# Conditioned transformer stack with three attention layers, MLPs and expert output head

A Trainium2 kernel in Tile, and a series of changes to it. Each change is traced through the code, then its result is given.

The kernel keeps the activations of 8 batches of 256 tokens resident in SBUF as 16 tiles `x0` to `x15` and takes them through four layers, with most weights loaded into the single-slot pools `wqkvp`, `wop` and `wbigp`. Each attention layer calls `project` one batch ahead: GpSimd and VectorE normalise rows, TensorE transposes and multiplies them into PSUM tiles tagged "mm", and VectorE or ScalarE evacuate those tiles. `attend` runs `softmax` for head i and `weighted` for head i - `lag`, with the normalised probabilities held in tiles `p` between the two. The MLP layers work on four token tiles at a time, and their down products accumulate in four PSUM tiles tagged "out". Tile derives every semaphore from the recorded reads and writes, and a tag's slot passes on only when the earlier tile's readers are done.

## The inputs

The reference program's inputs, by name, type and shape:

~~~text
x: float32 [8, 256, 512]
pos_BxS: int32 [8, 256]
cond_2048: float32 [8, 512]
mask_1x1xSxS_ff0: float32 [1, 1, 256, 256]
L0_cond_ln1_w: float32 [512]
L0_cond_ln1_tw: float32 [512, 512]
L0_cond_ln2_w: float32 [512]
L0_cond_ln2_tw: float32 [512, 512]
L0_cond_Wq: float32 [512, 512]
L0_cond_Wk: float32 [64, 512]
L0_cond_Wv: float32 [64, 512]
L0_cond_Wo: float32 [512, 512]
L0_cond_Wg: float32 [2048, 512]
L0_cond_Wu: float32 [2048, 512]
L0_cond_Wd: float32 [512, 2048]
L1_cond_Wqkv: float32 [1536, 512]
L1_cond_q_bias: float32 [512]
L1_cond_v_bias: float32 [512]
L1_cond_scale_mul_log: float32 [1, 16, 1, 1]
L1_cond_Wproj: float32 [512, 512]
L1_cond_bproj: float32 [512]
L1_cond_Wada: float32 [3072, 512]
L1_cond_bada: float32 [3072]
L1_cond_Wfc1: float32 [2048, 512]
L1_cond_bfc1: float32 [2048]
L1_cond_Wfc2: float32 [512, 2048]
L1_cond_bfc2: float32 [512]
L2_cond_W_ada: float32 [1024, 512]
L2_cond_b_ada: float32 [1024]
L2_cond_Wq: float32 [512, 512]
L2_cond_Wkd: float32 [128, 512]
L2_cond_Wku: float32 [128, 128]
L2_cond_Wvu: float32 [128, 128]
L2_cond_Wo: float32 [512, 512]
L3_cond_W1: float32 [8, 64, 256]
L3_cond_b1: float32 [8, 256]
L3_cond_W2: float32 [8, 256, 64]
L3_cond_b2: float32 [8, 64]
L3_cond_emb_W: float32 [512, 1024]
L3_cond_emb_b: float32 [1024]
L3_cond_ln_g: float32 [512]
L3_cond_ln_b: float32 [512]
L3_cond_out_W: float32 [512, 512]
L3_cond_out_b: float32 [512]
~~~

## The kernel

This version passes the check below.

~~~python
import math
from contextlib import ExitStack
import numpy as np
import concourse.bacc as bacc
import concourse.bass as bass
import concourse.tile as tile
from concourse import mybir
from concourse.bass_utils import run_bass_kernel_spmd
from concourse.masks import make_identity
F32 = mybir.dt.float32
I32 = mybir.dt.int32
AF = mybir.ActivationFunctionType
ALU = mybir.AluOpType
AX = mybir.AxisListType
PSUM = bass.MemoryType.PSUM
P = 128
B, S, D = 8, 256, 512
NT = B * S // P
TB = S // P
KC = D // P
BIG = 3.0e38
BUFS = {"mm": 3}
MASKED = -1.0e30
VEC = {}
_at = 0
for _name, _n in (
    ("ln1_w", 4), ("ln2_w", 4), ("bscale", 8), ("bshift", 8), ("bfc1", 16), ("b_ada", 8),
    ("emb_b", 8), ("ln_g", 4), ("ln_b", 4), ("b1", 16),
):
    VEC[_name] = (_at, _n)
    _at += _n
N_VEC = _at
ROWS = ("q_bias", "v_bias", "bproj", "bfc2", "b2", "out_b", "bgamma1", "bgamma2")
def _bits(v, lsb):
    return math.floor(v / 2.0**lsb) * 2.0**lsb
PERIOD = 4096 * 2 * math.pi
HIGH, _rest = [], PERIOD
for _lsb in (8, 1, -6, -13, -20):
    HIGH.append(_bits(_rest, _lsb))
    _rest -= HIGH[-1]
HIGH.append(_rest)
LOW, _rest = [], 2 * math.pi
for _lsb in (-9, -21):
    LOW.append(_bits(_rest, _lsb))
    _rest -= LOW[-1]
LOW.append(_rest)
ROUND = 1.5 * 2.0**23
PI_BELOW = 3.1415925
def constants():
    f32 = np.float32
    inv_freq = (f32(1.0) / f32(10000.0) ** (np.arange(0, 64, 2, dtype=f32) / f32(64))).astype(f32)
    freqs = (f32(1.0) / f32(10000.0) ** (np.arange(0, 32, 2, dtype=f32) / f32(32))).astype(f32)
    ang = np.arange(S, dtype=f32)[:, None] * freqs[None, :]
    cos = np.cos(ang.astype(np.float64)).astype(f32)
    sin = np.sin(ang.astype(np.float64)).astype(f32)
    rope = np.stack([np.concatenate([cos, cos], 1), np.concatenate([-sin, sin], 1)], 1)
    rope = rope.reshape(TB, P, 2, 32).transpose(1, 0, 2, 3)
    i, k = np.arange(S)[:, None], np.arange(S)[None, :]
    hidden = ((np.abs(k - i) > 64) & (k % 64 != 0)) | (k // P > i // P)
    mask = np.where(hidden, f32(MASKED), f32(0.0))
    mask = np.concatenate([mask[:P, :P], mask[P:, :]], 1)
    return {
        "inv_freq": np.ascontiguousarray(inv_freq[None, :]),
        "rope2": np.ascontiguousarray(rope),
        "mask2": np.ascontiguousarray(mask),
    }
def layout(inputs):
    a = {k: np.asarray(v) for k, v in inputs.items()}
    def t(name):
        return np.ascontiguousarray(a[name].T)
    def col(v):
        return v.reshape(-1, P).T
    def grouped(w):
        return w.reshape(4, 4, 32, D).transpose(1, 0, 2, 3).reshape(D, D)
    bada = a["L1_cond_bada"].reshape(6, D)
    vec = {
        "ln1_w": col(a["L0_cond_ln1_w"]), "ln2_w": col(a["L0_cond_ln2_w"]),
        "bscale": col(bada[2:4]), "bshift": col(bada[4:6]), "bfc1": col(a["L1_cond_bfc1"]),
        "b_ada": col(a["L2_cond_b_ada"]), "emb_b": col(a["L3_cond_emb_b"]),
        "ln_g": col(a["L3_cond_ln_g"]), "ln_b": col(a["L3_cond_ln_b"]), "b1": col(a["L3_cond_b1"]),
    }
    rows = {
        "q_bias": a["L1_cond_q_bias"], "v_bias": a["L1_cond_v_bias"], "bproj": a["L1_cond_bproj"],
        "bfc2": a["L1_cond_bfc2"], "b2": a["L3_cond_b2"].reshape(-1), "out_b": a["L3_cond_out_b"],
        "bgamma1": bada[0], "bgamma2": bada[1],
    }
    return {
        "x": np.ascontiguousarray(a["x"].reshape(B * S, D)),
        "posT": np.ascontiguousarray(a["pos_BxS"].reshape(NT, P).T),
        "condT": np.ascontiguousarray(a["cond_2048"].T),
        "bias": np.ascontiguousarray(a["mask_1x1xSxS_ff0"].reshape(S, S)),
        "vec": np.ascontiguousarray(np.concatenate([vec[k] for k in VEC], 1)),
        "rows": np.ascontiguousarray(np.stack([rows[k] for k in ROWS])),
        "sm_log": np.ascontiguousarray(a["L1_cond_scale_mul_log"].reshape(1, 16)),
        "tw1T": t("L0_cond_ln1_tw"), "tw2T": t("L0_cond_ln2_tw"),
        "wq0T": t("L0_cond_Wq"),
        "wkv0T": np.ascontiguousarray(np.concatenate([a["L0_cond_Wk"], a["L0_cond_Wv"]], 0).T),
        "wo0T": t("L0_cond_Wo"), "wgT": t("L0_cond_Wg"), "wuT": t("L0_cond_Wu"),
        "wdT": t("L0_cond_Wd"),
        "wqkvT": t("L1_cond_Wqkv"), "wprojT": t("L1_cond_Wproj"), "wada1T": t("L1_cond_Wada"),
        "wfc1T": t("L1_cond_Wfc1"), "wfc2T": t("L1_cond_Wfc2"),
        "wada2T": t("L2_cond_W_ada"),
        "wq2T": np.ascontiguousarray(grouped(a["L2_cond_Wq"]).T), "wkdT": t("L2_cond_Wkd"),
        "wkvuT": np.ascontiguousarray(
            np.concatenate([a["L2_cond_Wku"], a["L2_cond_Wvu"]], 0).T
        ),
        "wo2T": grouped(np.ascontiguousarray(a["L2_cond_Wo"].T)),
        "w1": np.ascontiguousarray(
            a["L3_cond_W1"].reshape(4, 2 * 64, 256).transpose(1, 0, 2)
        ),
        "w2": np.ascontiguousarray(
            a["L3_cond_W2"].reshape(8, 2, P, 64).transpose(2, 0, 1, 3)
        ),
        "emb_W": np.ascontiguousarray(a["L3_cond_emb_W"]),
        "out_W": np.ascontiguousarray(a["L3_cond_out_W"]),
    }
class Program:
    def __init__(self, ctx, tc, d, out):
        self.ctx, self.tc, self.nc, self.d, self.out = ctx, tc, tc.nc, d, out
        self.n = 0
    def pool(self, ctx, name, bufs=1, psum=False):
        return ctx.enter_context(
            self.tc.tile_pool(
                name=name, bufs=bufs, reuse_waits="tile", **({"space": PSUM} if psum else {})
            )
        )
    def t(self, pool, shape, tag, bufs=None, dtype=F32):
        self.n += 1
        bufs = bufs or BUFS.get(tag)
        kw = {} if bufs is None else {"bufs": bufs}
        return pool.tile(list(shape), dtype, tag=tag, name=f"{tag}_{self.n}", **kw)
    def setup(self):
        nc, d, ctx = self.nc, self.d, self.ctx
        self.const = self.pool(ctx, "const")
        self.xp = self.pool(ctx, "xp")
        self.wqkvp = self.pool(ctx, "wqkvp")
        self.wop = self.pool(ctx, "wop")
        self.wbigp = self.pool(ctx, "wbigp")
        c = self.const
        self.condT = self.t(c, [P, KC, B], "condT")
        nc.sync.dma_start(self.condT, d["condT"].rearrange("(k p) b -> p k b", p=P))
        self.vec = self.t(c, [P, N_VEC], "vec")
        nc.sync.dma_start(self.vec, d["vec"])
        self.pos = self.t(c, [P, NT], "pos", dtype=I32)
        nc.sync.dma_start(self.pos, d["posT"])
        self.inv_freq = self.t(c, [P, 32], "inv_freq")
        nc.sync.dma_start(self.inv_freq, d["inv_freq"].to_broadcast([P, 32]))
        self.ident = self.t(c, [P, P], "ident")
        make_identity(nc, self.ident)
        self.neg_half = self.t(c, [P, 32], "neg_half")
        nc.gpsimd.memset(self.neg_half, -0.5)
        self.half_pi = self.t(c, [P, 1], "half_pi")
        nc.gpsimd.memset(self.half_pi, math.pi / 2)
        self.x = [self.t(self.xp, [P, D], f"x{i}") for i in range(NT)]
        self.mod0 = self.t(c, [P, 8, B], "mod0")
        self.mod1 = self.t(c, [P, 16, B], "mod1")
        self.mod2 = self.t(c, [P, 8, B], "mod2")
        self.mod3 = self.t(c, [P, 8, B], "mod3")
        self.gammas = self.t(c, [B, 2, D], "gammas")
        self.scondT = self.t(c, [P, KC, B], "scondT")
        nc.scalar.activation(self.scondT, self.condT, AF.Silu)
    def load_x(self, i):
        self.nc.sync.dma_start(self.x[i], self.d["x"][i * P : (i + 1) * P, :])
    def load(self, out, name):
        self.nc.sync.dma_start(out, self.d[name].rearrange("(k p) f -> p k f", p=P))
    def v(self, name):
        at, n = VEC[name]
        return self.vec[:, at : at + n]
    def vb(self, name):
        n = VEC[name][1]
        return self.v(name).unsqueeze(2).to_broadcast([P, n, B])
    def row(self, pool, name):
        t = self.t(pool, [P, D], f"row_{name}")
        i = ROWS.index(name)
        self.nc.sync.dma_start(t, self.d["rows"][i : i + 1, :].to_broadcast([P, D]))
        return t
    def modulation(self, ps, w, at, n, cond):
        m = self.t(ps, [P, D], "mm")
        for c in range(n):
            for k in range(KC):
                self.nc.tensor.matmul(
                    m[:, c * B : (c + 1) * B],
                    w[:, k, at + c * P : at + (c + 1) * P],
                    cond[:, k, :],
                    start=(k == 0),
                    stop=(k == KC - 1),
                )
        return m[:, : n * B].rearrange("p (c b) -> p c b", b=B)
    def ada_01_load(self):
        w = self.t(self.wbigp, [P, KC, 4096], "wbig")
        self.load(w[:, :, 0:512], "tw1T")
        self.load(w[:, :, 512:1024], "tw2T")
        self.ada01 = w
    def ada_0(self, ps):
        nc = self.nc
        m = self.modulation(ps, self.ada01, 0, 8, self.condT)
        at = VEC["ln1_w"][0]
        ln_w = self.vec[:, at : at + 8].unsqueeze(2).to_broadcast([P, 8, B])
        nc.vector.scalar_tensor_tensor(self.mod0, m, 1.0, ln_w, ALU.add, ALU.mult)
    def ada_1_load(self):
        for i in range(3):
            self.nc.sync.dma_start(
                self.ada01[:, :, 1024 * (i + 1) : 1024 * (i + 2)],
                self.d["wada1T"][:, 1024 * i : 1024 * (i + 1)].rearrange("(k p) f -> p k f", p=P),
            )
    def ada_1(self, pool, ps):
        nc = self.nc
        bg = self.t(pool, [B, 2, D], "bgamma", 1)
        i = ROWS.index("bgamma1")
        nc.sync.dma_start(
            bg, self.d["rows"][i : i + 2, :].unsqueeze(0).to_broadcast([B, 2, D])
        )
        for g in range(2):
            m = self.t(ps, [P, D], "mm")
            for k in range(KC):
                nc.tensor.matmul(
                    m[:B, :],
                    self.scondT[:, k, :],
                    self.ada01[:, k, 1024 + g * D : 1024 + (g + 1) * D],
                    start=(k == 0),
                    stop=(k == KC - 1),
                )
            nc.vector.tensor_tensor(self.gammas[:, g, :], m[:B, :], bg[:, g, :], ALU.add)
        m = self.modulation(ps, self.ada01, 2048, 16, self.scondT)
        nc.vector.scalar_tensor_tensor(
            self.mod1[:, 0:8, :], m[:, 0:8, :], 1.0, self.vb("bscale"), ALU.add, ALU.add
        )
        nc.vector.tensor_tensor(self.mod1[:, 8:16, :], m[:, 8:16, :], self.vb("bshift"), ALU.add)
    def ada_23_load(self):
        w = self.t(self.wbigp, [P, KC, 4096], "wbig")
        self.load(w[:, :, 0:1024], "wada2T")
        self.load(w[:, :, 1024:2048], "emb_W")
        self.ada23 = w
    def ada_23(self, ps):
        nc = self.nc
        m = self.modulation(ps, self.ada23, 0, 8, self.condT)
        b = self.vb("b_ada")
        nc.vector.scalar_tensor_tensor(
            self.mod2[:, 0:4, :], m[:, 0:4, :], 1.0, b[:, 0:4, :], ALU.add, ALU.add
        )
        nc.vector.tensor_tensor(self.mod2[:, 4:8, :], m[:, 4:8, :], b[:, 4:8, :], ALU.add)
        m = self.modulation(ps, self.ada23, 1024, 8, self.scondT)
        b = self.vb("emb_b")
        s = self.t(self.const, [P, 8, B], "eo")
        nc.vector.scalar_tensor_tensor(
            s[:, 0:4, :], m[:, 0:4, :], 1.0, b[:, 0:4, :], ALU.add, ALU.add
        )
        nc.vector.tensor_tensor(s[:, 4:8, :], m[:, 4:8, :], b[:, 4:8, :], ALU.add)
        nc.vector.tensor_tensor(self.mod3[:, 0:4, :], s[:, 0:4, :], self.vb("ln_g"), ALU.mult)
        nc.vector.tensor_tensor(self.mod3[:, 4:8, :], s[:, 0:4, :], self.vb("ln_b"), ALU.mult)
        nc.vector.tensor_tensor(
            self.mod3[:, 4:8, :], self.mod3[:, 4:8, :], s[:, 4:8, :], ALU.add
        )
    def normed(self, pool, x, eps, rms=False, bufs=4):
        nc = self.nc
        st = self.t(pool, [P, 6], "st", 4)
        mv = self.t(pool, [P, 2], "mv", 4)
        r = self.t(pool, [P, 1], "r", 4)
        n = self.t(pool, [P, D], "n", bufs)
        nc.vector.bn_stats(st, x)
        nc.vector.bn_aggr(mv, st)
        if rms:
            nc.vector.scalar_tensor_tensor(
                r, mv[:, 0:1], mv[:, 0:1], mv[:, 1:2], ALU.mult, ALU.add
            )
            nc.gpsimd.tensor_scalar(r, r, eps, None, ALU.add)
            nc.gpsimd.tensor_tensor(r, r, self.neg_half[:, 0:1], ALU.pow)
            nc.gpsimd.tensor_scalar(n, x, r, None, ALU.mult)
        else:
            nc.gpsimd.tensor_scalar(r, mv[:, 1:2], eps, None, ALU.add)
            nc.gpsimd.tensor_tensor(r, r, self.neg_half[:, 0:1], ALU.pow)
            nc.gpsimd.tensor_scalar(n, x, mv[:, 0:1], r, ALU.subtract, ALU.mult)
        return n
    def copy(self, i, out, in_, scale=None):
        if i % 2 == 0:
            if scale is None:
                self.nc.vector.tensor_copy(out, in_)
            else:
                self.nc.vector.tensor_scalar(out, in_, scale, None, ALU.mult)
        elif scale is None:
            self.nc.scalar.copy(out, in_)
        else:
            self.nc.scalar.activation(out, in_, AF.Copy, scale=scale)
    def modulated(self, i, out, in_, scale, shift):
        if shift is None:
            self.copy(i, out, in_, scale)
        elif i % 2 == 0:
            self.nc.vector.tensor_scalar(out, in_, scale, shift, ALU.mult, ALU.add)
        else:
            self.nc.scalar.activation(out, in_, AF.Identity, bias=shift, scale=scale)
    def feature_major(self, ps, tag, rows, hT, evacuate):
        per = min(len(rows) * P, 512)
        fit = 512 // per
        for c0 in range(0, KC, fit):
            m = self.t(ps, [P, 512], tag)
            for c in range(fit):
                for j, r in enumerate(rows):
                    self.nc.tensor.transpose(
                        m[:, c * per + j * P : c * per + (j + 1) * P],
                        r[:, (c0 + c) * P : (c0 + c + 1) * P],
                        self.ident,
                    )
            for c in range(fit):
                for b in range(per // S):
                    evacuate(
                        c0 + c + b,
                        hT[:, c0 + c, b * S : (b + 1) * S],
                        m[:, c * per + b * S : c * per + (b + 1) * S],
                        c0 + c,
                        b,
                    )
    def h(self, pool, ps, tag, tiles, eps, mod, scale_at, shift_at, rms=False, bufs=1):
        rows = [self.normed(pool, self.x[i], eps, rms, len(tiles)) for i in tiles]
        hT = self.t(pool, [P, KC, len(tiles) * P], "hT", bufs)
        b0 = tiles[0] // TB
        def evacuate(i, out, in_, c, b):
            scale = mod[:, scale_at + c, b0 + b : b0 + b + 1]
            shift = None if shift_at is None else mod[:, shift_at + c, b0 + b : b0 + b + 1]
            self.modulated(i, out, in_, scale, shift)
        self.feature_major(ps, tag, rows, hT, evacuate)
        return hT
    def product(self, out, lhsT, rhs, n=KC):
        for k in range(n):
            self.nc.tensor.matmul(out, lhsT(k), rhs(k), start=(k == 0), stop=(k == n - 1))
    def rope(self, pool, out, in_, cos, sin, heads, half):
        nc = self.nc
        w = heads * 2 * half
        a = self.t(pool, [P, D], "rope_a", 2)
        b = self.t(pool, [P, D], "rope_b", 2)
        def halves(t):
            return t[:, :w].rearrange("p (h t e) -> p h t e", t=2, e=half)
        def spread(t, s):
            return t[:, s, :].unsqueeze(1).to_broadcast([P, heads, half])
        q, av, bv = halves(in_), halves(a), halves(b)
        for s in range(2):
            nc.vector.tensor_tensor(av[:, :, s, :], q[:, :, s, :], spread(cos, s), ALU.mult)
            nc.vector.tensor_tensor(bv[:, :, s, :], q[:, :, 1 - s, :], spread(sin, s), ALU.mult)
        return a[:, :w], b[:, :w]
    def attend(self, pool, ps, n_heads, hd, scores, value, ctxT, key_tiles=(2, 2), biased=None):
        nc = self.nc
        lag = 2
        per = P // hd
        wide = [n * P for n in key_tiles]
        at = [0, wide[0]]
        total = sum(wide)
        live = {}
        acc = {}
        def softmax(h):
            s = self.t(ps, [P, 512], "sc", 2)
            lhsT, rhs = scores(h)
            for q in range(TB):
                nc.tensor.matmul(
                    s[:, at[q] : at[q] + wide[q]], lhsT(q), rhs(wide[q]), start=True, stop=True
                )
            p = self.t(pool, [P, total], "p", 3)
            low = self.t(pool, [P, TB], "low", 6)
            tot = self.t(pool, [P, TB], "tot", 6)
            inv = self.t(pool, [P, TB], "inv", 6)
            if biased is None:
                nc.vector.tensor_reduce(
                    low, s.rearrange("p (q k) -> p q k", q=TB), AX.X, ALU.max, negate=True
                )
            for q in range(TB):
                cols = slice(at[q], at[q] + wide[q])
                src, sign = s, 1.0
                if biased is not None:
                    nc.vector.tensor_tensor_reduce(
                        p[:, cols], s[:, cols], biased[:, cols], -1.0, BIG, ALU.add, ALU.min,
                        low[:, q : q + 1],
                    )
                    src, sign = p, -1.0
                nc.scalar.activation(
                    p[:, cols], src[:, cols], AF.Exp, bias=low[:, q : q + 1], scale=sign,
                    accum_out=tot[:, q : q + 1],
                )
            nc.vector.reciprocal(inv, tot)
            for q in range(TB):
                cols = slice(at[q], at[q] + wide[q])
                nc.gpsimd.tensor_scalar(p[:, cols], p[:, cols], inv[:, q : q + 1], None, ALU.mult)
            live[h] = p
        def weighted(h):
            p = live.pop(h)
            m = self.t(ps, [P, 512], "pT", 2)
            cols, n = {}, 0
            for k in range(TB):
                for q in range(TB):
                    if k < key_tiles[q]:
                        cols[k, q] = n
                        nc.tensor.transpose(
                            m[:, n : n + P], p[:, at[q] + k * P : at[q] + (k + 1) * P], self.ident
                        )
                        n += P
            pT = self.t(pool, [P, total], "pTs", 2)
            self.copy(h, pT, m[:, :total])
            c, j = divmod(h, per)
            if j == 0:
                acc[c] = self.t(ps, [P, 512], "av", 1)
            o = acc[c][j * hd : (j + 1) * hd, :]
            if key_tiles == (TB,) * TB:
                for k in range(TB):
                    nc.tensor.matmul(
                        o[:, :S], value(h, k), pT[:, k * S : (k + 1) * S],
                        start=(k == 0), stop=(k == TB - 1),
                    )
            else:
                for q in range(TB):
                    for k in range(key_tiles[q]):
                        nc.tensor.matmul(
                            o[:, q * P : (q + 1) * P],
                            value(h, k),
                            pT[:, cols[k, q] : cols[k, q] + P],
                            start=(k == 0),
                            stop=(k == key_tiles[q] - 1),
                        )
            if j == per - 1:
                self.copy(c + 1, ctxT[:, c, :], acc.pop(c)[:, :S])
        for i in range(n_heads + lag):
            if i < n_heads:
                softmax(i)
            if i >= lag:
                weighted(i - lag)
    def angles(self, pool, tmp):
        nc = self.nc
        shape = [P, NT, 32]
        pos = self.t(tmp, [P, NT], "posf")
        nc.vector.tensor_copy(pos, self.pos)
        ang = self.t(tmp, shape, "ang")
        nc.vector.tensor_tensor(
            ang,
            pos.unsqueeze(2).to_broadcast(shape),
            self.inv_freq.unsqueeze(1).to_broadcast(shape),
            ALU.mult,
        )
        def rounded(tag, of, period):
            k = self.t(tmp, shape, tag)
            nc.vector.tensor_scalar(k, of, 1.0 / period, ROUND, ALU.mult, ALU.add)
            nc.vector.tensor_scalar(k, k, ROUND, None, ALU.subtract)
            return k
        def less(out, k, c):
            nc.vector.scalar_tensor_tensor(out, k, -c, ang, ALU.mult, ALU.add)
        high = rounded("high", ang, PERIOD)
        for c in HIGH[:3]:
            less(ang, high, c)
        rest = self.t(tmp, shape, "rest")
        less(rest, high, HIGH[3])
        low = rounded("low_k", rest, 2 * math.pi)
        for k, c in (
            (low, LOW[0]), (high, HIGH[3]), (low, LOW[1]), (high, HIGH[4]), (low, LOW[2]),
            (high, HIGH[5]),
        ):
            less(ang, k, c)
        nc.vector.tensor_scalar(ang, ang, PI_BELOW, -PI_BELOW, ALU.min, ALU.max)
        cos = self.t(pool, [P, NT, 1, 32], "cos0")
        sin = self.t(pool, [P, NT, 2, 32], "sin0")
        nc.scalar.activation(sin[:, :, 1, :], ang, AF.Sin)
        nc.scalar.activation(sin[:, :, 0, :], ang, AF.Sin, scale=-1.0)
        nc.scalar.activation(rest, ang, AF.Abs)
        nc.scalar.activation(cos[:, :, 0, :], rest, AF.Sin, bias=self.half_pi, scale=-1.0)
        return cos, sin
    def layer0_attention(self):
        nc, d = self.nc, self.d
        with ExitStack() as ctx:
            pool = self.pool(ctx, "a0")
            ps = self.pool(ctx, "a0ps", psum=True)
            self.ada_01_load()
            for i in range(TB):
                self.load_x(i)
            w = self.t(self.wqkvp, [P, KC, 1536], "wqkv")
            self.load(w[:, :, 0:512], "wq0T")
            self.load(w[:, :, 512:640], "wkv0T")
            wo = self.t(self.wop, [P, KC, D], "wo")
            self.load(wo, "wo0T")
            for i in range(TB, 2 * TB):
                self.load_x(i)
            self.ada_1_load()
            for i in range(2 * TB, NT):
                self.load_x(i)
            with ExitStack() as tmp:
                cos, sin = self.angles(pool, self.pool(tmp, "ang"))
            self.ada_0(ps)
            def project(b):
                hT = self.h(
                    pool, ps, "mm", [TB * b, TB * b + 1], 1e-6, self.mod0, 0, None, rms=True
                )
                qT = self.t(pool, [P, KC, S], "qT", 2)
                kT = self.t(pool, [P, S], "kT", 2)
                v = self.t(pool, [P, TB, 64], "v", 2)
                for t in range(TB):
                    i = TB * b + t
                    cs = cos[:, i, 0:1, :].to_broadcast([P, 2, 32])
                    sn = sin[:, i, :, :]
                    tok = slice(t * P, (t + 1) * P)
                    q = self.t(ps, [P, 512], "mm")
                    self.product(q, lambda k: hT[:, k, tok], lambda k: w[:, k, 0:512])
                    qa, qb = self.rope(pool, q, q, cs, sn, 8, 32)
                    qr = self.t(pool, [P, D], "qr", 2)
                    nc.gpsimd.tensor_tensor(qr, qa, qb, ALU.add)
                    kv = self.t(ps, [P, 512], "mm")
                    self.product(
                        kv[:, 0:128], lambda k: hT[:, k, tok], lambda k: w[:, k, 512:640]
                    )
                    ka, kb = self.rope(pool, kv, kv, cs, sn, 1, 32)
                    nc.scalar.copy(v[:, t, :], kv[:, 64:128])
                    kr = self.t(pool, [P, 2, 64], "kr", 2)
                    for s in range(2):
                        nc.gpsimd.tensor_tensor(kr[:, s, :], ka, kb, ALU.add)
                    m = self.t(ps, [P, 512], "mm")
                    for c in range(KC):
                        nc.tensor.transpose(
                            m[:, c * P : (c + 1) * P], qr[:, c * P : (c + 1) * P], self.ident
                        )
                    self.copy(
                        t, qT[:, :, tok], m.rearrange("p (c q) -> p c q", c=KC), 0.125
                    )
                    m = self.t(ps, [P, 512], "mm")
                    nc.tensor.transpose(m[:, :P], kr.rearrange("p s e -> p (s e)"), self.ident)
                    self.copy(t + 1, kT[:, tok], m[:, :P])
                return qT, kT, v
            def finish(b, ctxT):
                for t in range(TB):
                    x = self.x[TB * b + t]
                    o = self.t(ps, [P, 512], "mm")
                    self.product(
                        o, lambda k: ctxT[:, k, t * P : (t + 1) * P], lambda k: wo[:, k, :]
                    )
                    nc.vector.tensor_tensor(x, x, o, ALU.add)
            ready = project(0)
            for b in range(B):
                qT, kT, v = ready
                if b + 1 < B:
                    ready = project(b + 1)
                if b == 0:
                    self.ada_1(pool, ps)
                    self.ada_23_load()
                if b == 1:
                    self.ada_23(ps)
                    self.load_big("wgT", "wuT")
                def scores(h):
                    c, j = divmod(h, 2)
                    rows = slice(64 * j, 64 * j + 64)
                    return (
                        lambda q: qT[rows, c, q * P : (q + 1) * P],
                        lambda n: kT[rows, 0:n],
                    )
                ctxT = self.t(pool, [P, KC, S], "ctxT", 2)
                self.attend(pool, ps, 8, 64, scores, lambda h, k: v[:, k, :], ctxT)
                finish(b, ctxT)
    def load_big(self, *names):
        w = self.t(self.wbigp, [P, KC, 4096], "wbig")
        flat = w.rearrange("p k f -> p (k f)")
        views = []
        for i, name in enumerate(names):
            n = self.d[name].shape[0] // P
            view = flat[:, 8192 * i : 8192 * (i + 1)].rearrange("p (k f) -> p k f", k=n)
            self.load(view, name)
            views.append(view)
        self.big = views
    def mlp(self, ctx, pool, ps, chunk, width, unit, down, h, finish):
        nc = self.nc
        n_tiles = chunk
        ahead = h(0)
        for c in range(NT // n_tiles):
            hT = ahead
            outs = [self.t(ps, [P, 512], "out", n_tiles) for _ in range(n_tiles)]
            n = width // P
            def accumulate(i, a):
                for t in range(n_tiles):
                    nc.tensor.matmul(
                        outs[t], a[:, t * P : (t + 1) * P], down[:, i, :],
                        start=(i == 0), stop=(i == n - 1),
                    )
            last = None
            for i in range(n):
                a = unit(hT, i)
                if last is not None:
                    accumulate(i - 1, last)
                last = a
                if i == 1 and c + 1 < NT // n_tiles:
                    ahead = h(c + 1)
            accumulate(n - 1, last)
            for t in range(n_tiles):
                finish(c * n_tiles + t, outs[t])
    def layer0_mlp(self):
        nc = self.nc
        with ExitStack() as ctx:
            pool = self.pool(ctx, "m0")
            ps = self.pool(ctx, "m0ps", psum=True)
            wg, wu = self.big
            wd = self.t(pool, [P, 16, D], "wd")
            self.load(wd, "wdT")
            self.load_layer1()
            def h(c):
                return self.h(
                    pool, ps, "tr", range(4 * c, 4 * c + 4), 1e-6, self.mod0, 4, None, rms=True,
                    bufs=2,
                )
            def unit(hT, i):
                cols = slice(i * P, (i + 1) * P)
                g = self.t(ps, [P, 512], "gu", 3)
                self.product(g, lambda k: wg[:, k, cols], lambda k: hT[:, k, :])
                u = self.t(ps, [P, 512], "gu", 3)
                self.product(u, lambda k: wu[:, k, cols], lambda k: hT[:, k, :])
                s = self.t(pool, [P, 512], "s", 2)
                nc.scalar.activation(s, g, AF.Silu)
                a = self.t(pool, [P, 512], "a", 3)
                nc.vector.tensor_tensor(a, s, u, ALU.mult)
                return a
            def finish(i, o):
                nc.vector.tensor_tensor(self.x[i], self.x[i], o, ALU.add)
            self.mlp(ctx, pool, ps, 4, 2048, unit, wd, h, finish)
    def load_layer1(self):
        self.w1qkv = self.t(self.wqkvp, [P, KC, 1536], "wqkv")
        self.load(self.w1qkv, "wqkvT")
        self.w1o = self.t(self.wop, [P, KC, D], "wo")
        self.load(self.w1o, "wprojT")
    def gamma(self, pool, ps, tag, b, g):
        m = self.t(ps, [P, 512], tag)
        self.nc.tensor.matmul(
            m, self.ident[0:B, b : b + 1].to_broadcast([B, P]), self.gammas[:, g, :],
            start=True, stop=True,
        )
        t = self.t(pool, [P, D], "gamma", 1)
        self.nc.scalar.copy(t, m)
        return t
    def gated(self, pool, x, o, bias, gamma):
        nc = self.nc
        y = self.t(pool, [P, D], "y", 2)
        nc.vector.tensor_tensor(y, o, bias, ALU.add)
        nc.gpsimd.tensor_tensor(y, y, gamma, ALU.mult)
        nc.gpsimd.tensor_tensor(x, x, y, ALU.add)
    def layer1_attention(self):
        nc, d = self.nc, self.d
        with ExitStack() as ctx:
            pool = self.pool(ctx, "a1")
            ps = self.pool(ctx, "a1ps", psum=True)
            w, wo = self.w1qkv, self.w1o
            q_bias = self.row(pool, "q_bias")
            v_bias = self.row(pool, "v_bias")
            bproj = self.row(pool, "bproj")
            bias = self.t(pool, [P, TB * S], "bias")
            nc.sync.dma_start(
                bias.rearrange("p (q k) -> p q k", q=TB),
                d["bias"].rearrange("(q p) k -> p q k", p=P),
            )
            sm = self.t(pool, [P, 16], "sm")
            nc.sync.dma_start(sm, d["sm_log"].to_broadcast([P, 16]))
            nc.vector.tensor_scalar(sm, sm, float(np.log(np.float32(100.0))), None, ALU.min)
            nc.scalar.activation(sm, sm, AF.Exp)
            self.load_big("wfc1T", "wfc2T")
            def heads(t):
                return t.rearrange("p (h e) -> p h e", e=32)
            def project(b):
                hT = self.h(
                    pool, ps, "mm", [TB * b, TB * b + 1], 1e-6, self.mod1, 0, 8
                )
                qT = self.t(pool, [P, KC, S], "qT", 2)
                kT = self.t(pool, [P, KC, S], "kT", 2)
                v = self.t(pool, [P, TB, D], "v", 2)
                for t in range(TB):
                    tok = slice(t * P, (t + 1) * P)
                    def part(i):
                        m = self.t(ps, [P, 512], "mm")
                        self.product(
                            m, lambda k: hT[:, k, tok], lambda k: w[:, k, i * D : (i + 1) * D]
                        )
                        return m
                    ss = self.t(pool, [P, 32], "ss", 2)
                    sq = self.t(pool, [P, D], "sq", 1)
                    q = part(0)
                    qs = self.t(pool, [P, D], "qs", 2)
                    nc.vector.tensor_tensor(qs, q, q_bias, ALU.add)
                    nc.scalar.activation(sq, qs, AF.Square)
                    nc.vector.tensor_reduce(ss[:, 0:16], heads(sq), AX.X, ALU.add)
                    k_ = part(1)
                    ks = self.t(pool, [P, D], "ks", 2)
                    nc.scalar.copy(ks, k_)
                    sq = self.t(pool, [P, D], "sq", 1)
                    nc.scalar.activation(sq, ks, AF.Square)
                    nc.vector.tensor_reduce(ss[:, 16:32], heads(sq), AX.X, ALU.add)
                    nc.gpsimd.tensor_scalar(ss, ss, 1e-24, None, ALU.max)
                    nc.gpsimd.tensor_tensor(ss, ss, self.neg_half, ALU.pow)
                    nc.gpsimd.tensor_tensor(ss[:, 0:16], ss[:, 0:16], sm, ALU.mult)
                    vp = part(2)
                    nc.vector.tensor_tensor(v[:, t, :], vp, v_bias, ALU.add)
                    for y, yT, at in ((qs, qT, 0), (ks, kT, 16)):
                        by = ss[:, at : at + 16].unsqueeze(2).to_broadcast([P, 16, 32])
                        nc.gpsimd.tensor_tensor(heads(y), heads(y), by, ALU.mult)
                        m = self.t(ps, [P, 512], "mm")
                        for c in range(KC):
                            nc.tensor.transpose(
                                m[:, c * P : (c + 1) * P], y[:, c * P : (c + 1) * P], self.ident
                            )
                        self.copy(
                            t + at // 16, yT[:, :, tok], m.rearrange("p (c q) -> p c q", c=KC)
                        )
                return qT, kT, v
            def finish(b, ctxT):
                gamma = self.gamma(pool, ps, "mm", b, 0)
                for t in range(TB):
                    o = self.t(ps, [P, 512], "mm")
                    self.product(
                        o, lambda k: ctxT[:, k, t * P : (t + 1) * P], lambda k: wo[:, k, :]
                    )
                    self.gated(pool, self.x[TB * b + t], o, bproj, gamma)
            ready = project(0)
            for b in range(B):
                qT, kT, v = ready
                if b + 1 < B:
                    ready = project(b + 1)
                def scores(h):
                    c, j = divmod(h, 4)
                    rows = slice(32 * j, 32 * j + 32)
                    return (
                        lambda q: qT[rows, c, q * P : (q + 1) * P],
                        lambda n: kT[rows, c, 0:n],
                    )
                ctxT = self.t(pool, [P, KC, S], "ctxT", 1)
                self.attend(
                    pool, ps, 16, 32, scores, lambda h, k: v[:, k, h * 32 : (h + 1) * 32], ctxT,
                    biased=bias,
                )
                finish(b, ctxT)
    def layer1_mlp(self):
        nc = self.nc
        with ExitStack() as ctx:
            pool = self.pool(ctx, "m1")
            ps = self.pool(ctx, "m1ps", psum=True)
            w1, w2 = self.big
            bfc2 = self.row(pool, "bfc2")
            bfc1 = self.v("bfc1")
            self.load_layer2()
            def h(c):
                return self.h(
                    pool, ps, "tr", range(4 * c, 4 * c + 4), 1e-6, self.mod1, 4, 12, bufs=2
                )
            def unit(hT, i):
                f = self.t(ps, [P, 512], "gu", 3)
                self.product(
                    f, lambda k: w1[:, k, i * P : (i + 1) * P], lambda k: hT[:, k, :]
                )
                a = self.t(pool, [P, 512], "a", 3)
                nc.scalar.activation(a, f, AF.Gelu_apprx_tanh, bias=bfc1[:, i : i + 1])
                return a
            gammas = {}
            def finish(i, o):
                b, t = divmod(i, TB)
                if t == 0:
                    gammas[b] = self.gamma(pool, ps, "tr", b, 1)
                self.gated(pool, self.x[i], o, bfc2, gammas[b])
            self.mlp(ctx, pool, ps, 4, 2048, unit, w2, h, finish)
    def load_layer2(self):
        w = self.t(self.wqkvp, [P, KC, 1536], "wqkv")
        self.load(w[:, :, 0:512], "wq2T")
        self.load(w[:, :, 512:640], "wkdT")
        self.nc.sync.dma_start(w[:, 0, 640:896], self.d["wkvuT"])
        self.w2 = w
        self.w2o = self.t(self.wop, [P, KC, D], "wo")
        self.load(self.w2o, "wo2T")
    def layer2(self):
        nc, d = self.nc, self.d
        with ExitStack() as ctx:
            pool = self.pool(ctx, "a2")
            ps = self.pool(ctx, "a2ps", psum=True)
            w, wo = self.w2, self.w2o
            rope = self.t(pool, [P, TB, 2, 2, 16], "rope2")
            nc.sync.dma_start(
                rope.rearrange("p t c s e -> p t c (s e)"), d["rope2"]
            )
            mask = self.t(pool, [P, 384], "mask")
            nc.sync.dma_start(mask, d["mask2"])
            self.load_layer3()
            def project(b):
                hT = self.h(pool, ps, "mm", [TB * b, TB * b + 1], 1e-5, self.mod2, 0, 4)
                qT = self.t(pool, [P, KC, S], "qT", 2)
                kT = self.t(pool, [P, S], "kT", 2)
                v = self.t(pool, [P, TB, P], "v", 2)
                m = self.t(ps, [P, 512], "mm")
                self.product(m[:, :S], lambda k: w[:, k, 512:640], lambda k: hT[:, k, :])
                cT = self.t(pool, [P, S], "cT", 2)
                nc.scalar.copy(cT, m[:, :S])
                for t in range(TB):
                    cs, sn = rope[:, t, 0, :, :], rope[:, t, 1, :, :]
                    tok = slice(t * P, (t + 1) * P)
                    q = self.t(ps, [P, 512], "mm")
                    self.product(q, lambda k: hT[:, k, tok], lambda k: w[:, k, 0:512])
                    qa, qb = self.rope(pool, q, q, cs, sn, 16, 16)
                    qr = self.t(pool, [P, D], "qr", 2)
                    nc.gpsimd.tensor_tensor(qr, qa, qb, ALU.add)
                    kv = self.t(ps, [P, 512], "mm")
                    nc.tensor.matmul(
                        kv[:, 0:256], cT[:, tok], w[:, 0, 640:896], start=True, stop=True
                    )
                    ka, kb = self.rope(pool, kv, kv, cs, sn, 4, 16)
                    nc.scalar.copy(v[:, t, :], kv[:, 128:256])
                    kr = self.t(pool, [P, P], "kr", 2)
                    nc.gpsimd.tensor_tensor(kr, ka, kb, ALU.add)
                    m = self.t(ps, [P, 512], "mm")
                    for c in range(KC):
                        nc.tensor.transpose(
                            m[:, c * P : (c + 1) * P], qr[:, c * P : (c + 1) * P], self.ident
                        )
                    self.copy(
                        t, qT[:, :, tok], m.rearrange("p (c q) -> p c q", c=KC),
                        1.0 / math.sqrt(32.0),
                    )
                    m = self.t(ps, [P, 512], "mm")
                    nc.tensor.transpose(m[:, :P], kr, self.ident)
                    self.copy(t + 1, kT[:, tok], m[:, :P])
                return qT, kT, v
            def finish(b, ctxT):
                for t in range(TB):
                    x = self.x[TB * b + t]
                    o = self.t(ps, [P, 512], "mm")
                    self.product(
                        o, lambda k: ctxT[:, k, t * P : (t + 1) * P], lambda k: wo[:, k, :]
                    )
                    nc.vector.tensor_tensor(x, x, o, ALU.add)
            ready = project(0)
            for b in range(B):
                qT, kT, v = ready
                if b + 1 < B:
                    ready = project(b + 1)
                def scores(h):
                    j, g = divmod(h, 4)
                    rows = slice(32 * g, 32 * g + 32)
                    return (
                        lambda q: qT[rows, j, q * P : (q + 1) * P],
                        lambda n: kT[rows, 0:n],
                    )
                ctxT = self.t(pool, [P, KC, S], "ctxT", 2)
                self.attend(
                    pool, ps, 16, 32, scores,
                    lambda h, k: v[:, k, (h % 4) * 32 : (h % 4 + 1) * 32], ctxT,
                    key_tiles=(1, 2), biased=mask,
                )
                finish(b, ctxT)
    def load_layer3(self):
        w = self.t(self.wbigp, [P, KC, 4096], "wbig").rearrange("p k f -> p (k f)")
        self.w3a = w[:, 0:1024].rearrange("p (c f) -> p c f", c=4)
        self.nc.sync.dma_start(self.w3a, self.d["w1"])
        self.w3b = w[:, 1024:2048].rearrange("p (e f l) -> p e f l", e=8, f=2)
        self.nc.sync.dma_start(
            self.w3b.rearrange("p e f l -> p (e f l)"),
            self.d["w2"].rearrange("p e f l -> p (e f l)"),
        )
        self.w3o = w[:, 2048:4096].rearrange("p (k f) -> p k f", k=KC)
        self.load(self.w3o, "out_W")
    def layer3(self):
        nc = self.nc
        n_tiles = 4
        n_chunks = NT // n_tiles
        b1 = self.v("b1")
        with ExitStack() as ctx:
            pool = self.pool(ctx, "l3")
            ps = self.pool(ctx, "l3ps", psum=True)
            b2 = self.row(pool, "b2")
            out_b = self.row(pool, "out_b")
            def experts(c):
                xT = self.t(pool, [P, KC, n_tiles * P], "xT", 2)
                rows = [self.x[n_tiles * c + t] for t in range(n_tiles)]
                self.feature_major(
                    ps, "tr", rows, xT, lambda i, out, in_, k, b: self.copy(i, out, in_)
                )
                ys = [self.t(ps, [P, 512], "y", n_tiles) for _ in range(n_tiles)]
                def hidden(e):
                    k, j = divmod(e, 2)
                    rows = slice(64 * j, 64 * j + 64)
                    got = []
                    for f in range(2):
                        m = self.t(ps, [P, 512], "h", 3)
                        nc.tensor.matmul(
                            m, self.w3a[rows, k, f * P : (f + 1) * P], xT[rows, k, :],
                            start=True, stop=True,
                        )
                        g = self.t(pool, [P, 512], "g", 6)
                        nc.scalar.activation(
                            g, m, AF.Gelu, bias=b1[:, 2 * e + f : 2 * e + f + 1]
                        )
                        got.append(g)
                    return got
                def project(e, g):
                    for t in range(n_tiles):
                        for f in range(2):
                            nc.tensor.matmul(
                                ys[t][:, 64 * e : 64 * e + 64],
                                g[f][:, t * P : (t + 1) * P],
                                self.w3b[:, e, f, :],
                                start=(f == 0),
                                stop=(f == 1),
                            )
                last = hidden(0)
                for e in range(1, 8):
                    ahead = hidden(e)
                    project(e - 1, last)
                    last = ahead
                project(7, last)
                got = []
                for t in range(n_tiles):
                    y = self.t(pool, [P, D], "y", 2 * n_tiles)
                    nc.vector.tensor_tensor(y, ys[t], b2, ALU.add)
                    got.append(y)
                return got
            def styled(c, ys):
                rows = [self.normed(pool, y, 1e-5) for y in ys]
                sT = self.t(pool, [P, KC, n_tiles * P], "sT", 1)
                b0 = c * n_tiles // TB
                def evacuate(i, out, in_, k, b):
                    at = b0 + b
                    nc.scalar.activation(
                        out, in_, AF.Silu,
                        bias=self.mod3[:, 4 + k, at : at + 1],
                        scale=self.mod3[:, k, at : at + 1],
                    )
                self.feature_major(ps, "tr", rows, sT, evacuate)
                for t in range(n_tiles):
                    i = n_tiles * c + t
                    o = self.t(ps, [P, 512], "h", 3)
                    self.product(
                        o, lambda k: sT[:, k, t * P : (t + 1) * P], lambda k: self.w3o[:, k, :]
                    )
                    z = self.t(pool, [P, D], "z", 3)
                    nc.vector.tensor_tensor(z, o, out_b, ALU.add)
                    nc.gpsimd.tensor_tensor(z, z, self.x[i], ALU.add)
                    nc.sync.dma_start(self.out[i * P : (i + 1) * P, :], z)
            ready = experts(0)
            for c in range(n_chunks):
                ys = ready
                if c + 1 < n_chunks:
                    ready = experts(c + 1)
                styled(c, ys)
    def dump(self):
        for i in range(NT):
            self.nc.sync.dma_start(self.out[i * P : (i + 1) * P, :], self.x[i])
    def run(self, stop=99):
        self.setup()
        steps = [
            self.layer0_attention, self.layer0_mlp, self.layer1_attention, self.layer1_mlp,
            self.layer2, self.layer3,
        ]
        for i, s in enumerate(steps[:stop]):
            s()
        if stop < len(steps):
            self.dump()
def make(arrays, stop=99):
    nc = bacc.Bacc("TRN2", target_bir_lowering=False, num_devices=1)
    d = {
        k: nc.dram_tensor(f"in_{k}", a.shape, mybir.dt.from_np(a.dtype), kind="ExternalInput").ap()
        for k, a in arrays.items()
    }
    out = nc.dram_tensor("out", (B * S, D), F32, kind="ExternalOutput").ap()
    with tile.TileContext(nc) as tc:
        with ExitStack() as ctx:
            Program(ctx, tc, d, out).run(stop)
    return nc
def kernel(**inputs):
    arrays = {**layout(inputs), **constants()}
    nc = make(arrays)
    r = run_bass_kernel_spmd(nc, [{f"in_{k}": a for k, a in arrays.items()}], core_ids=[0])
    return r.results[0]["out"].reshape(B, S, D)
~~~

## The check

Each version is built for the chip and then run in the instruction-level simulator with its race detector on. The run must end, and the outputs must be finite and agree with the reference within bounds. A version can fail by a data race (a PSUM bank conflict among them), a semaphore race, a deadlock, NaN or inf, wrong values, a read of memory that it has not written, or a refusal by the build. The simulator fills memory that was never written with NaN and refuses most reads of bytes that still belong to an earlier tile. Tile gives a tile its slot at its first write; tiles of one tag take their slots in the order in which the code first writes them, while other ready work may be reordered; a deadlock over slots is found when the kernel is built.

## Change 1, to the kernel above

~~~diff
--- before.py
+++ after.py
@@ -352,7 +352,7 @@
                 nc.tensor.matmul(
                     s[:, at[q] : at[q] + wide[q]], lhsT(q), rhs(wide[q]), start=True, stop=True
                 )
-            p = self.t(pool, [P, total], "p", 3)
+            p = self.t(pool, [P, total], "p", lag + 1)
             low = self.t(pool, [P, TB], "low", 6)
             tot = self.t(pool, [P, TB], "tot", 6)
             inv = self.t(pool, [P, TB], "inv", 6)
@@ -376,7 +376,7 @@
             nc.vector.reciprocal(inv, tot)
             for q in range(TB):
                 cols = slice(at[q], at[q] + wide[q])
-                nc.gpsimd.tensor_scalar(p[:, cols], p[:, cols], inv[:, q : q + 1], None, ALU.mult)
+                nc.vector.tensor_scalar(p[:, cols], p[:, cols], inv[:, q : q + 1], None, ALU.mult)
             live[h] = p
         def weighted(h):
             p = live.pop(h)
~~~

The change writes the buffer count of `p` as `lag + 1` and moves the scaling of `p` by `inv` in `softmax` from GpSimd to the Vector engine. Two things are to be checked: whether the slots of `p` cover every tile held in `live` between `softmax` and `weighted`, and whether the in-place `tensor_scalar` reads `inv` and `p` only after `reciprocal` and `AF.Exp` have written them.

`p` is requested with `lag + 1` = 3 slots. The loop calls `softmax(i)` and then `weighted(i - lag)`, so on entry to `weighted(i - 2)` the dictionary `live` holds heads i-2, i-1 and i, three tiles. The fourth, of `softmax(i + 1)`, takes the slot of head i-2. That tile's last readers are the `nc.tensor.transpose` calls of `weighted(i - 2)`, coded earlier and needing nothing of head i+1. Three slots cover the set.

Per head, ScalarE's two `AF.Exp` activations write `p[:, cols]` and `tot`, `nc.vector.reciprocal(inv, tot)` writes `inv`, and `nc.vector.tensor_scalar` reads `p` and `inv[:, q : q + 1]`. Tile records both read-after-write pairs from the tile accesses and makes the semaphores for them.

The second pair now lies on one engine. The Trainium skill, "VectorE: DVE Perf Modes", states that a [P, 1] scalar read right after its writer is stale without a semaphore; the edge on `inv` supplies one. The transposes likewise wait for the scaled `p`, so both places hold.

Verdict: it passes the check.

Result: the version passed the check.

## Change 2, to the kernel above

~~~diff
--- before.py
+++ after.py
@@ -19,7 +19,7 @@
 TB = S // P
 KC = D // P
 BIG = 3.0e38
-BUFS = {"mm": 3}
+BUFS = {"mm": 2}
 MASKED = -1.0e30
 VEC = {}
 _at = 0
~~~

The change lowers the default buffer count of the tag "mm" in `BUFS` from three to two. Two things are to be checked: whether each `project` can go on with at most two "mm" tiles among `q`, `kv`, `m` and the results of `part` unreleased, and whether `modulation`, `feature_major` and `gamma` have each "mm" tile read and released without waiting on a later one.

In the code of `layer0_attention`, `q` is read by `self.rope` before `kv` is written, `kv` by `self.rope` and `nc.scalar.copy` before the first `m`, and each `m` by `self.copy` before the next. In `layer1_attention`, `part(0)` is read by the add into `qs`, `part(1)` by `nc.scalar.copy(ks, k_)`, `part(2)` by the add into `v`, each before the next "mm" tile. `layer2` adds one `m`, copied to `cT` before `q`. Readers write to `qT` and `kT` with two slots, and `project(b + 1)` takes those of batch b-1, whose `attend` is coded earlier. Every wait points backwards, so two slots suffice.

The tile of `modulation` is read by the vector operations that follow each call, each `m` of the loop in `ada_1` by the add after its products, and each `o` of `finish` by the add that follows it. `feature_major` evacuates `m` before the next `c0`, into an `hT` whose one slot waits only for the products of the previous `project`. In `gamma`, `nc.scalar.copy(t, m)` reads `m` at once, and `t` waits only for `gated` of the previous batch.

Each attention layer's PSUM pool now takes 2 + 2 + 2 + 1 = 7 banks for "mm", "sc", "pT" and "av", of 8. No wait closes a circle.

Verdict: it passes the check.

Result: the version passed the check.

## Change 3, to the kernel above

~~~diff
--- before.py
+++ after.py
@@ -203,9 +203,9 @@
                 self.ada01[:, :, 1024 * (i + 1) : 1024 * (i + 2)],
                 self.d["wada1T"][:, 1024 * i : 1024 * (i + 1)].rearrange("(k p) f -> p k f", p=P),
             )
-    def ada_1(self, pool, ps):
-        nc = self.nc
-        bg = self.t(pool, [B, 2, D], "bgamma", 1)
+    def ada_1(self, ps):
+        nc = self.nc
+        bg = self.t(self.const, [B, 2, D], "bgamma")
         i = ROWS.index("bgamma1")
         nc.sync.dma_start(
             bg, self.d["rows"][i : i + 2, :].unsqueeze(0).to_broadcast([B, 2, D])
@@ -251,12 +251,12 @@
         nc.vector.tensor_tensor(
             self.mod3[:, 4:8, :], self.mod3[:, 4:8, :], s[:, 4:8, :], ALU.add
         )
-    def normed(self, pool, x, eps, rms=False, bufs=4):
+    def normed(self, pool, x, eps, rms=False):
         nc = self.nc
         st = self.t(pool, [P, 6], "st", 4)
         mv = self.t(pool, [P, 2], "mv", 4)
         r = self.t(pool, [P, 1], "r", 4)
-        n = self.t(pool, [P, D], "n", bufs)
+        n = self.t(pool, [P, D], "n", 2)
         nc.vector.bn_stats(st, x)
         nc.vector.bn_aggr(mv, st)
         if rms:
@@ -310,7 +310,7 @@
                         b,
                     )
     def h(self, pool, ps, tag, tiles, eps, mod, scale_at, shift_at, rms=False, bufs=1):
-        rows = [self.normed(pool, self.x[i], eps, rms, len(tiles)) for i in tiles]
+        rows = [self.normed(pool, self.x[i], eps, rms) for i in tiles]
         hT = self.t(pool, [P, KC, len(tiles) * P], "hT", bufs)
         b0 = tiles[0] // TB
         def evacuate(i, out, in_, c, b):
@@ -530,7 +530,7 @@
                 if b + 1 < B:
                     ready = project(b + 1)
                 if b == 0:
-                    self.ada_1(pool, ps)
+                    self.ada_1(ps)
                     self.ada_23_load()
                 if b == 1:
                     self.ada_23(ps)
@@ -619,7 +619,7 @@
             m, self.ident[0:B, b : b + 1].to_broadcast([B, P]), self.gammas[:, g, :],
             start=True, stop=True,
         )
-        t = self.t(pool, [P, D], "gamma", 1)
+        t = self.t(pool, [P, D], "gamma", 2)
         self.nc.scalar.copy(t, m)
         return t
     def gated(self, pool, x, o, bias, gamma):
~~~

The change allocates `bgamma` from `self.const`, gives `n` in `normed` two buffers for every caller, and gives `gamma` two. Two things are to be checked: whether two slots of `n` suffice for all the rows that `h` and `styled` collect before `feature_major` transposes them, and whether the pools open with `a1` fit in SBUF alongside `bgamma` and the second `gamma`.

`n` has two slots. `a0`, `a1` and `a2` pass two rows, which fit. `layer0_mlp`, `layer1_mlp` and `styled` pass four: `feature_major` then has `fit` = 1 and reads all four rows for each `c0`. Row 2 waits for row 0, row 0 is held until `c0` = 3, and the next "tr" tile (one slot) waits for the first, which lacks row 2. That circle is a fault, but one of scheduling, done on leaving the `TileContext`; pools need their space first.

`bgamma` is [B, 2, D], 4 KiB reserved on every partition, now in `self.const`. `const` holds 7072 + 4096 bytes, and `x`, `wqkv`, `wo` and `wbig` take 32 + 24 + 8 + 64 KiB, in all 138.9 KiB. `a1` needs 72 KiB of large tiles, two `gamma` included, and 1.25 KiB of small ones padded to 32 bytes: 73.25 KiB.

The Trainium skill, "SBUF — State Buffer", leaves 208 KiB per partition after the descriptor scratch. Only 69.1 KiB remain for `a1`, so the build cannot place it.

Verdict: the build refuses it.

Result: the version was refused by the build.

~~~text
ValueError: Not enough space for pool "a1" with 73.25 kb per partition, max_allocated=0 in MemoryType.SB. There was 68.9375 kb per partition left
  Pool allocated at kernel.py:122
  line 957, in kernel: nc = make(arrays)
  line 952, in make: with ExitStack() as ctx:
~~~

## Change 4, to the kernel above

~~~diff
--- before.py
+++ after.py
@@ -338,7 +338,7 @@
         return a[:, :w], b[:, :w]
     def attend(self, pool, ps, n_heads, hd, scores, value, ctxT, key_tiles=(2, 2), biased=None):
         nc = self.nc
-        lag = 2
+        lag = 3
         per = P // hd
         wide = [n * P for n in key_tiles]
         at = [0, wide[0]]
@@ -352,7 +352,7 @@
                 nc.tensor.matmul(
                     s[:, at[q] : at[q] + wide[q]], lhsT(q), rhs(wide[q]), start=True, stop=True
                 )
-            p = self.t(pool, [P, total], "p", 3)
+            p = self.t(pool, [P, total], "p", lag + 1)
             low = self.t(pool, [P, TB], "low", 6)
             tot = self.t(pool, [P, TB], "tot", 6)
             inv = self.t(pool, [P, TB], "inv", 6)
@@ -442,7 +442,7 @@
         for c in HIGH[:3]:
             less(ang, high, c)
         rest = self.t(tmp, shape, "rest")
-        less(rest, high, HIGH[3])
+        less(rest, high, sum(HIGH[3:]))
         low = rounded("low_k", rest, 2 * math.pi)
         for k, c in (
             (low, LOW[0]), (high, HIGH[3]), (low, LOW[1]), (high, HIGH[4]), (low, LOW[2]),
@@ -672,7 +672,7 @@
                     nc.scalar.activation(sq, qs, AF.Square)
                     nc.vector.tensor_reduce(ss[:, 0:16], heads(sq), AX.X, ALU.add)
                     k_ = part(1)
-                    ks = self.t(pool, [P, D], "ks", 2)
+                    ks = self.t(pool, [P, D], "ks", 1)
                     nc.scalar.copy(ks, k_)
                     sq = self.t(pool, [P, D], "sq", 1)
                     nc.scalar.activation(sq, ks, AF.Square)
~~~

The change raises `lag` to 3 with `lag + 1` buffers for `p`, computes `rest` with `sum(HIGH[3:])`, and gives `ks` one buffer. Two things are to be checked: whether the single `ks` slot is released by its transposes before the next token tile's copy needs it, and whether the pools `a0`, `a1` and `a2` fit in SBUF with four `p` tiles.

`ks` is written by `nc.scalar.copy(ks, k_)`, squared, scaled in place on GpSimd, and last read by the transposes of the `(ks, kT, 16)` pass. The copy of the next token tile waits for those transposes. They are coded earlier and write an "mm" tile that precedes the next `part(0)`, so nothing they need depends on the waiting copy. One slot suffices.

With `lag` = 3, `live` holds heads i-3 to i when `weighted(i - 3)` starts: four tiles for four slots. `a0` grows by 2 KiB to 62.94, and `ang` adds 8.06. `a1` gains 2 KiB for `p` and gives back 2 for `ks`, staying at 71.25. `a2` has 54.94, its `p` being 1.5 KiB each. The outer pools take 134.9 KiB, so the peak is 206.2 of 208 KiB.

`rest` only selects the integer `low` and is later overwritten by `AF.Abs`. `sum(HIGH[3:])` brings it nearer the true remainder, while `ang` still subtracts each part separately. "sc" keeps two slots, so PSUM stays at 8 banks.

Verdict: it passes the check.

Result: the version passed the check.

## Change 5, to the kernel above

~~~diff
--- before.py
+++ after.py
@@ -619,7 +619,7 @@
             m, self.ident[0:B, b : b + 1].to_broadcast([B, P]), self.gammas[:, g, :],
             start=True, stop=True,
         )
-        t = self.t(pool, [P, D], "gamma", 1)
+        t = self.t(pool, [P, D], "gamma", 2)
         self.nc.scalar.copy(t, m)
         return t
     def gated(self, pool, x, o, bias, gamma):
~~~

The change gives the tile `gamma`, allocated in the function of that name, two buffers where it had one. Two things are to be checked: whether the pool `a1`, with everything else open beside it, fits in SBUF with a second `gamma` slot of [P, D], and whether each `gamma` tile keeps its slot until `gated` has read it for both token tiles of its batch in `layer1_mlp`.

Outside `a1`, `x` takes 32 KiB, `wqkv` 24, `wo` 8 and `wbig` 64, and the tiles of `const` take 7072 bytes with `half_pi` padded to 32: 134.91 KiB in all. In `a1` the three rows take 6 KiB, `bias` 2, `n` 4, `hT` 4, `qT`, `kT` and `v` 24, `sq` 2, `qs` and `ks` 8, `p` 6, `pTs` 4, `ctxT` 4, `y` 4, and two `gamma` 4: 72 KiB. `sm`, `ss`, `st`, `mv`, `r`, `low`, `tot` and `inv`, padded to 32 bytes per tile, add 1280 bytes, which gives 73.25 KiB.

The Trainium skill, "SBUF — State Buffer", gives 224 KiB per partition less 16 KiB of descriptor scratch, so 208 KiB. The sum is 208.16 KiB, and the pool does not fit.

In `layer1_mlp`, `finish` makes `gammas[b]` at `t == 0`, and `gated` reads it for both values of t before the next batch's tile is made; its slot is held until then. That place holds, but the build refuses `a1` for space.

Verdict: the build refuses it.

Result: the version was refused by the build.

~~~text
ValueError: Not enough space for pool "a1" with 73.25 kb per partition, max_allocated=0 in MemoryType.SB. There was 72.9375 kb per partition left
  Pool allocated at kernel.py:122
  line 957, in kernel: nc = make(arrays)
  line 952, in make: with ExitStack() as ctx:
~~~
